# A change to a kernel

A Trainium2 kernel in raw Bass for eight cores. Each change is traced through the code before it is run; then its result is given, and at the end why.

## The inputs

From the reference program:

~~~python
kernel_name = 'mk_seq_preln_d1_jaxref_1024_8058e7'
def setup_inputs(seed: int = 0):
    np.random.seed(seed)
    _w = jnp.asarray
    def _L0_attn_setup():
        import jax, jax.numpy as jnp
        import numpy as np
        import math
        HIDDEN = 1024
        HEADS = 16
        HEAD_DIM = HIDDEN // HEADS
        NUM_FEATURES = 64
        B, N = (4, 4096)
        def _feature_map(x, rf):
            proj = jnp.einsum('bhnd,fd->bhnf', x, rf) / jnp.sqrt(jnp.float32(NUM_FEATURES))
            norm = jnp.linalg.norm(x, axis=-1, keepdims=True)
            return jnp.exp(proj - norm)
        key = jax.random.key(seed)
        ks = jax.random.split(key, 5)
        x = jax.random.normal(ks[0], (B, N, HIDDEN), dtype=jnp.float32)
        w_qkv = jax.random.normal(ks[1], (3 * HIDDEN, HIDDEN), dtype=jnp.float32) / math.sqrt(HIDDEN)
        w_out = jax.random.normal(ks[2], (HIDDEN, HIDDEN), dtype=jnp.float32) / math.sqrt(HIDDEN)
        b_out = jnp.zeros((HIDDEN,), dtype=jnp.float32)
        random_features = jax.random.normal(ks[3], (NUM_FEATURES, HEAD_DIM), dtype=jnp.float32)
        return {'x': x, 'w_qkv': w_qkv, 'w_out': w_out, 'b_out': b_out, 'random_features': random_features}
    _L0_attn_in = _L0_attn_setup()
    def _L0_ffn_setup():
        import jax, jax.numpy as jnp
        import numpy as np
        HIDDEN = 1024
        INTER = 4096
        key = jax.random.key(seed)
        k1, k2, k3, k4, k5 = jax.random.split(key, 5)
        hidden_states = jax.random.normal(k1, (4, 2048, HIDDEN), dtype=jnp.float32)
        W1 = jax.random.normal(k2, (HIDDEN, INTER), dtype=jnp.float32) * (1.0 / np.sqrt(HIDDEN))
        b1 = jax.random.normal(k3, (INTER,), dtype=jnp.float32) * 0.02
        W2 = jax.random.normal(k4, (INTER, HIDDEN), dtype=jnp.float32) * (1.0 / np.sqrt(INTER))
        b2 = jax.random.normal(k5, (HIDDEN,), dtype=jnp.float32) * 0.02
        return {'hidden_states': hidden_states, 'W1': W1, 'b1': b1, 'W2': W2, 'b2': b2}
    _L0_ffn_in = _L0_ffn_setup()
    _d = {
        "L0_attn_x": _L0_attn_in["x"],
        "L0_attn_w_qkv": _L0_attn_in["w_qkv"],
        "L0_attn_w_out": _L0_attn_in["w_out"],
        "L0_attn_b_out": _L0_attn_in["b_out"],
        "L0_attn_random_features": _L0_attn_in["random_features"],
        "L0_ffn_W1": _L0_ffn_in["W1"],
        "L0_ffn_b1": _L0_ffn_in["b1"],
        "L0_ffn_W2": _L0_ffn_in["W2"],
        "L0_ffn_b2": _L0_ffn_in["b2"],
    }
    _x0 = _d["L0_attn_x"]
    _d["L0_attn_x"] = jax.random.normal(jax.random.fold_in(jax.random.key(seed), 1), (8, 2048, 1024), dtype=_x0.dtype)
    del _x0
    return _d
~~~

## The kernel

This version passes the check below. Parts that the changes do not touch are left out, as marked.

~~~python
import math
import numpy as np
from contextlib import ExitStack
import concourse.bass as bass
import concourse.mybir as mybir
from concourse.bass_utils import run_bass_kernel_spmd
F32 = mybir.dt.float32
BF16 = mybir.dt.bfloat16
AF = mybir.ActivationFunctionType
OP = mybir.AluOpType
NCORES = 8
D = 1024
T = 2048
INTER = 4096
NT = T // 128
NC = 4
def build_nc():
    nc = bass.Bass("TRN2", target_bir_lowering=False)
    x_h = nc.dram_tensor("x", [T, D], F32, kind="ExternalInput").ap()
    wq_h = nc.dram_tensor("wq", [128, 8 * 1024], F32, kind="ExternalInput").ap()
    wk_h = nc.dram_tensor("wk", [128, 8 * 1024], F32, kind="ExternalInput").ap()
    wv_h = nc.dram_tensor("wv", [128, 8 * 1024], F32, kind="ExternalInput").ap()
    wo_h = nc.dram_tensor("wo", [128, 8 * 1024], F32, kind="ExternalInput").ap()
    w1_h = nc.dram_tensor("w1", [128, 8 * 4096], F32, kind="ExternalInput").ap()
    w2_h = nc.dram_tensor("w2", [128, 32 * 1024], F32, kind="ExternalInput").ap()
    id_h = nc.dram_tensor("ident", [128, 128], F32, kind="ExternalInput").ap()
    rf2_h = nc.dram_tensor("rf2", [128, 128], F32, kind="ExternalInput").ap()
    obk_h = nc.dram_tensor("obk", [128, 128], F32, kind="ExternalInput").ap()
    nqw_h = nc.dram_tensor("nqw", [128, 64], F32, kind="ExternalInput").ap()
    exp_h = nc.dram_tensor("expf", [128, 1024], F32, kind="ExternalInput").ap()
    bout_h = nc.dram_tensor("bout", [128, 1024], F32, kind="ExternalInput").ap()
    b1_h = nc.dram_tensor("b1", [128, 32], F32, kind="ExternalInput").ap()
    b2_h = nc.dram_tensor("b2", [128, 1024], F32, kind="ExternalInput").ap()
    out_h = nc.dram_tensor("out", [T, D], F32, kind="ExternalOutput").ap()
    es = ExitStack()
    with es:
        def sbuf(n, sh, dt, stack=es):
            return stack.enter_context(nc.sbuf_tensor(n, sh, dt))
        def sem(n):
            return es.enter_context(nc.semaphore(n))
        xr = sbuf("xr", [128, NT * 1024], F32)
        uT = sbuf("uT", [128, NC * 4096], BF16)
        cst = sbuf("cst", [128, 4], F32)
        b1s = sbuf("b1_sb", [128, 32], F32)
        bias = sbuf("bias_rows", [128, 1024], F32)
        ident = sbuf("ident_bf", [128, 128], BF16)
        rf2b = sbuf("rf2_bf", [128, 128], BF16)
        obkb = sbuf("obk_bf", [128, 128], BF16)
        onec = sbuf("onec_bf", [128, 8], BF16)
        nqwb = sbuf("nqw_bf", [128, 64], BF16)
        expfb = sbuf("expf_bf", [128, 1024], BF16)
        ssb = sbuf("s_sb", [128, 8], F32)
        bnst = [sbuf(f"bnst{i}", [128, 12], F32) for i in range(2)]
        mv = sbuf("mv", [128, 2 * 32], F32)
        lnv = sbuf("lnv", [128, 32], F32)
        rstd = sbuf("rstd", [128, 32], F32)
        nkl = sbuf("nkl", [128, 64], F32)
        nk = [sbuf(f"nk{i}", [128, 64], F32) for i in range(NC)]
# ... lines 59 to 69 left out
        esx = ExitStack()
        wkb = sbuf("wk_bf", [128, 8192], BF16, esx)
        wvb = sbuf("wv_bf", [128, 8192], BF16, esx)
        esx.close()
        esx = ExitStack()
        qp = [sbuf(f"qp{i}", [128, 4096], BF16, esx) for i in range(2)]
        kvb = sbuf("KV_bf", [128, 1024], BF16, esx)
        scols = sbuf("s_cols", [128, 256], BF16, esx)
        rE = sbuf("rE", [128, 512], F32, esx)
        rL = sbuf("rL", [128, 512], F32, esx)
        rRb = sbuf("rRb", [128, 512], BF16, esx)
        esx.close()
        w2c = [sbuf(f"w2_c{i}", [128, 4096], BF16) for i in range(2)]
# ... lines 83 to 85 left out
        kqb = sbuf("ksq_b", [128, 4096], BF16, esy)
        esy.close()
        w2a = [sbuf(f"w2_a{i}", [128, 4096], BF16) for i in range(2)]
        esz = ExitStack()
        kpre = [sbuf(f"kpre{i}", [128, 1024], F32, esz) for i in range(2)]
        kp = [sbuf(f"kp{i}", [128, 1024], BF16, esz) for i in range(2)]
        vb = [sbuf(f"v{i}", [128, 1024], BF16, esz) for i in range(2)]
        esz.close()
        w1a = [sbuf(f"w1_a{i}", [128, 4096], BF16) for i in range(2)]
        kb, kq = [kb0, kb1, kb2, kb3], [kqa, kqb]
        q_c, sqq = kb3, kqb
        h = [wqb, h_odd]
        W1s = [w1a, [wob[:, 0:4096], wob[:, 4096:8192]]]
        W2s = [w2a, w2c]
        esp = ExitStack()
        Tb = [esp.enter_context(nc.psum_tensor(f"T{i}", [128, 1024], BF16)) for i in range(8)]
        esp.close()
        PP = [es.enter_context(nc.psum_tensor(f"P{i}", [128, 1024], F32)) for i in range(4)]
        def bank(i):
            return PP[i // 2][:, (i % 2) * 512:(i % 2 + 1) * 512]
        TBK = [2 + n % 2 for n in range(16)] + [0, 1, 6, 7] * 3 + [6, 7, 0, 1]
# ... lines 107 to 110 left out
        m_wv = [sem(f"wv_in{i}") for i in range(2)]
        m_wq = [sem(f"wq_in{i}") for i in range(2)]
        m_wo = [sem(f"wo_in{i}") for i in range(2)]
        m_w1 = [sem(f"w1_in{i}") for i in range(8)]
        m_w2 = [sem(f"w2_in{i}") for i in range(8)]
        m_out = sem("out_done")
        p_t, p_k, p_nk, p_v, p_p, p_kv, p_ks = [
            sem("pe_" + n) for n in ("tr", "k", "nk", "v", "projk", "kv", "ksum")]
        p_q, p_pj, p_nq, p_den, p_rb, p_m, p_wo, p_h, p_o = [
            sem("pe_" + n) for n in ("q", "projq", "nq", "den", "rb", "m", "wo", "h", "o")]
        a_lnv, a_rs, a_ut, a_k, a_nkl, a_nk, a_kp, a_v, a_kvb, a_q, a_qp, a_rl, a_re, a_rE, a_rn, a_rr, a_m, a_h = [
            sem("act_" + n) for n in ("lnv", "rstd", "uT", "k", "nkl", "nk", "kp", "v", "kvb", "q", "qp", "rl",
                                      "re", "rE", "rn", "rr", "m", "h")]
        a_warm = sem("act_table")
        d_id = sem("dve_ident")
        d_init, d_bn, d_mv, d_u, d_sk, d_kpre, d_ss, d_kz, d_kvb, d_sc, d_sq, d_rD, d_qs, d_m, d_x, d_o = [
            sem("dve_" + n) for n in ("init", "bn", "mv", "u", "sqk", "kpre", "ksum", "kvzero", "kvb", "scols",
                                      "sqq", "rD", "qs", "m", "x", "o")]
        g_u = sem("pool_u")
        d_b1, d_b2 = sem("dve_bout"), sem("dve_b2")
        N_INIT = 4
        def xt(g):
            return xr[:, g * 1024:(g + 1) * 1024]
        def sp_prog(s):
            def xload(g):
                s.dma_start(out=xt(g), in_=x_h[g * 128:(g + 1) * 128, :]).then_inc(m_x[g], 16)
# ... lines 137 to 149 left out
            for n in range(15):
                s.wait_ge(d_o, 48 + n + 1)
                s.dma_start(out=out_h[n * 128:(n + 1) * 128, :], in_=xt(n)).then_inc(m_out, 16)
            for r in range(2):
                s.wait_ge(d_o, 64 + r)
                s.dma_start(out=out_h[15 * 128:16 * 128, r * 512:(r + 1) * 512],
                            in_=xr[:, 15 * 1024 + r * 512:15 * 1024 + (r + 1) * 512]).then_inc(m_out, 16)
            s.wait_ge(m_out, 17 * 16)
        def pool_prog(g):
            def load(out, in_, s):
                g.dma_start(out=out, in_=in_).then_inc(s, 16)
            g.wait_ge(m_x[0], 16)
            for j in range(8):
                load(wkb[:, j * 1024:(j + 1) * 1024], wk_h[:, j * 1024:(j + 1) * 1024], m_wk[j])
                if j == 3:
                    for n in range(2):
                        g.wait_ge(a_rs, n + 1)
                        g.tensor_scalar(out=ub[n][:], in0=xt(n), scalar1=mv[:, 2 * n:2 * n + 1],
                                        scalar2=rstd[:, n:n + 1], op0=OP.subtract, op1=OP.mult).then_inc(g_u, 1)
            load(obkb[:], obk_h, m_ob)
            load(rf2b[:], rf2_h, m_rf)
# ... lines 171 to 174 left out
            load(nqwb[:], nqw_h, m_nw)
            g.wait_ge(p_nk, 3)
            load(wqb[:, 4096:8192], wq_h[:, 4096:8192], m_wq[1])
            g.wait_ge(p_p, 8)
            for i in range(2):
                load(wob[:, i * 4096:(i + 1) * 4096], wo_h[:, i * 4096:(i + 1) * 4096], m_wo[i])
            g.wait_ge(p_p, 12)
            load(wqb[:, 0:4096], wq_h[:, 0:4096], m_wq[0])
            def w1(i, dst):
                load(dst, w1_h[:, i * 4096:(i + 1) * 4096], m_w1[i])
            def w2(i, dst):
                load(dst, w2_h[:, i * 4096:(i + 1) * 4096], m_w2[i])
            g.wait_ge(p_ks, 16)
            for i in range(2):
                w1(i, W1s[0][i][:])
            g.wait_ge(p_pj, 32)
            g.wait_ge(p_nq, 4)
            for i in range(2):
                w2(i, W2s[0][i][:])
# ... lines 194 to 204 left out
        def pe_prog(t):
            free = {}
            def take(*banks):
                for b in banks:
                    for s, v in free.get(b, ()):
                        t.wait_ge(s, v)
            def tr(n):
                b = TBK[n]
                take(b)
                if n < 2:
                    t.wait_ge(g_u, n + 1)
                else:
                    t.wait_ge(d_u, n - 1)
                for dc in range(8):
                    ins = t.transpose(Tb[b][:, dc * 128:(dc + 1) * 128], ub[n % 2][:, dc * 128:(dc + 1) * 128],
                                      ident[:])
                ins.then_inc(p_t, 1)
                free[b] = [(a_ut, n + 1)]
            def kgroup(c, j):
                b = j % 2
                take(b)
                if c == 0:
                    t.wait_ge(m_wk[j], 16)
                if j == 0:
                    t.wait_ge(a_ut, 4 * c + 4)
                for dc in range(8):
                    ins = t.matmul(bank(b), wkb[:, (j * 8 + dc) * 128:(j * 8 + dc + 1) * 128],
                                   uT[:, c * 4096 + dc * 512:c * 4096 + (dc + 1) * 512], start=dc == 0, stop=dc == 7)
                ins.then_inc(p_k, 1)
                free[b] = [(a_k, c * 8 + j + 1)]
            def nkprod(c, b):
                take(b)
                if c == 0:
                    t.wait_ge(m_ob, 16)
                t.wait_ge(d_sk, c * 8 + 8)
                for s4 in range(4):
                    for j in range(8):
                        ins = t.matmul(bank(b)[:, s4 * 16:(s4 + 1) * 16],
                                       kq[c % 2][:, j * 512 + s4 * 128:j * 512 + (s4 + 1) * 128],
                                       obkb[:, 16 * j:16 * (j + 1)], start=j == 0, stop=j == 7)
                ins.then_inc(p_nk, 1)
                free[b] = [(a_nkl, c + 1)]
            def vprod(g):
                c, s4 = g // 4, g % 4
                for r in range(2):
                    b = 4 + r
                    take(b)
                    for dc in range(8):
                        if g == 0 and r == 0 and dc % 4 == 0:
                            t.wait_ge(m_wv[dc // 4], 16)
                        ins = t.matmul(bank(b), uT[:, c * 4096 + dc * 512 + s4 * 128:
                                                   c * 4096 + dc * 512 + (s4 + 1) * 128],
                                       wvb[:, dc * 1024 + r * 512:dc * 1024 + (r + 1) * 512],
                                       start=dc == 0, stop=dc == 7)
                    ins.then_inc(p_v, 1)
                    free[b] = [(a_v, 2 * g + r + 1)]
            def projk(g):
                c, s4 = g // 4, g % 4
                take(2, 3)
                if g == 0:
                    t.wait_ge(m_rf, 16)
                t.wait_ge(a_k, c * 8 + 8)
                for p in range(8):
                    ins = t.matmul(PP[1][:, p * 128:(p + 1) * 128],
                                   kb[c][:, p * 512 + s4 * 128:p * 512 + (s4 + 1) * 128], rf2b[:],
                                   start=True, stop=True)
                ins.then_inc(p_p, 1)
                free[2] = free[3] = [(d_kpre, g + 1)]
            def kvks(g, b):
                t.wait_ge(a_kp, g + 1)
                t.wait_ge(a_v, 2 * g + 2)
                for p in range(8):
                    ins = t.matmul(PP[3][:, p * 128:(p + 1) * 128], vb[g % 2][:, p * 128:(p + 1) * 128],
                                   kp[g % 2][:, p * 128:(p + 1) * 128],
                                   start=g == 0 and p % 4 == 0, stop=g == NT - 1, skip_group_check=True)
                ins.then_inc(p_kv, 1)
                take(b)
                for p in range(8):
                    ins = t.matmul(bank(b)[:, p:p + 1], kp[g % 2][:, p * 128:(p + 1) * 128], onec[:, 0:1],
                                   start=True, stop=True)
                ins.then_inc(p_ks, 1)
                free[b] = [(d_ss, g + 1)]
            def kstage(c):
                for j in range(8):
                    kgroup(c, j)
                    if c >= 1 and j == 1:
                        nkprod(c - 1, 4)
                    if c == 0:
                        if j in (3, 5, 7):
                            tr(4 + (3, 5, 7).index(j))
                        if j == 7:
                            tr(7)
                    elif c < 3 and j % 2 == 1:
                        tr(4 * (c + 1) + j // 2)
            def sstage(c):
                for s4 in range(4):
                    g = 4 * c + s4
                    vprod(g)
                    if g == 0:
                        nkprod(3, 0)
                    projk(g)
                    if g > 0:
                        kvks(g - 1, 1)
            def projq(c, p):
                b = 2 + p % 2
                take(b)
                t.wait_ge(a_q, c * 8 + p + 1)
                t.matmul(bank(b), rf2b[:], q_c[:, p * 512:(p + 1) * 512], start=True, stop=True).then_inc(p_pj, 1)
                free[b] = [(a_qp, c * 8 + p + 1)]
            def nqprod(c):
                take(2)
                if c == 0:
                    t.wait_ge(m_nw, 16)
                t.wait_ge(d_sq, c * 8 + 8)
                for a in range(2):
                    for i in range(4):
                        p = 2 * i + a
                        ins = t.matmul(bank(2)[32 * i:32 * (i + 1), :], nqwb[:, 32 * a:32 * (a + 1)],
                                       sqq[:, p * 512:(p + 1) * 512], start=a == 0, stop=a == 1,
                                       tile_position=(0, 32 * i))
                ins.then_inc(p_nq, 1)
                free[2] = [(a_rl, c + 1)]
            def den(c):
                take(3)
                t.wait_ge(a_qp, c * 8 + 8)
                if c == 0:
                    t.wait_ge(d_sc, 4)
                for a in range(2):
                    for i in range(4):
                        p = 2 * i + a
                        ins = t.matmul(bank(3)[32 * i:32 * (i + 1), :], scols[:, 32 * p:32 * (p + 1)],
                                       qp[c % 2][:, p * 512:(p + 1) * 512], start=a == 0, stop=a == 1,
                                       tile_position=(0, 32 * i))
                ins.then_inc(p_den, 1)
                free[3] = [(d_rD, c + 1)]
            def rb(c, p):
                b = 4 + p % 2
                take(b)
                if p == 0:
                    if c == 0:
                        t.wait_ge(m_ex, 16)
                    t.wait_ge(a_rr, c + 1)
                t.matmul(bank(b), expfb[:, p * 128:(p + 1) * 128], rRb[:], start=True, stop=True).then_inc(p_rb, 1)
                free[b] = [(d_qs, c * 8 + p + 1)]
            def mprod(p):
                take(6, 7)
                if p == 0:
                    t.wait_ge(a_kvb, 1)
                    t.wait_ge(d_kvb, 1)
                if p % 4 == 0:
                    t.wait_ge(m_wo[p // 4], 16)
                for r in range(2):
                    ins = t.matmul(bank(6 + r), kvb[:, p * 128:(p + 1) * 128],
                                   wob[:, p * 1024 + r * 512:p * 1024 + (r + 1) * 512], start=True, stop=True)
                ins.then_inc(p_m, 1)
                free[6] = free[7] = [(a_m, p + 1), (d_m, p + 1)]
            def wo(g, lo):
                c, s4 = g // 4, g % 4
                take(lo, lo + 1)
                if s4 == 0:
                    t.wait_ge(d_qs, c * 8 + 8)
                    if c == 0:
                        t.wait_ge(a_m, 8)
                        t.wait_ge(d_m, 8)
                for p in range(8):
                    for r in range(2):
                        ins = t.matmul(bank(lo + r), qp[c % 2][:, p * 512 + s4 * 128:p * 512 + (s4 + 1) * 128],
                                       wob[:, p * 1024 + r * 512:p * 1024 + (r + 1) * 512], start=p == 0, stop=p == 7)
                ins.then_inc(p_wo, 1)
                free[lo] = free[lo + 1] = [(d_x, g + 1)]
            def qstage(c):
                for j in range(8):
                    b = j % 2
                    take(b)
                    if c == 0 and j % 4 == 0:
                        t.wait_ge(m_wq[j // 4], 16)
                    for dc in range(8):
                        ins = t.matmul(bank(b), wqb[:, (j * 8 + dc) * 128:(j * 8 + dc + 1) * 128],
                                       uT[:, c * 4096 + dc * 512:c * 4096 + (dc + 1) * 512],
                                       start=dc == 0, stop=dc == 7)
                    ins.then_inc(p_q, 1)
                    free[b] = [(a_q, c * 8 + j + 1)]
                    if j > 0:
                        projq(c, j - 1)
                    if c == 0:
                        if j == 0:
                            kvks(NT - 1, 4)
                            free[6] = free[7] = [(a_kvb, 1), (d_kvb, 1)]
                        if j >= 3:
                            mprod(j - 3)
                    elif c == 1:
                        if j == 0:
                            den(0)
                        if j < 3:
                            mprod(5 + j)
                        if j >= 4:
                            rb(0, 2 * (j - 4))
                            rb(0, 2 * (j - 4) + 1)
                    else:
                        if j in (2, 3):
                            tr(16 + 4 * (c - 2) + j)
                        if 3 <= j <= 6:
                            rb(c - 1, 2 * (j - 3))
                            rb(c - 1, 2 * (j - 3) + 1)
                if c < 2:
                    projq(c, 7)
                    nqprod(c)
            def wostage(c):
                for s4 in range(4):
                    wo(4 * c + s4, 4 + 2 * (s4 % 2))
                    if s4 == 0 and c > 0:
                        projq(c + 1, 7)
                        nqprod(c + 1)
                    if s4 == 1:
                        den(c + 1)
                    if s4 >= 2:
                        tr(16 + 4 * c + s4 - 2)
            def ffn1(gp, th, ic):
                lo = 2 * (ic % 2)
                take(lo, lo + 1)
                if ic % 4 == 0:
                    t.wait_ge(m_w1[2 * gp + ic // 4], 16)
                    if gp == 0 and ic == 0:
                        t.wait_ge(a_ut, 16 + 8 * (th + 1))
                w = W1s[gp % 2][ic // 4]
                for dc in range(8):
                    for r in range(2):
                        ch = 2 * th + r
                        ins = t.matmul(bank(lo + r), w[:, (ic % 4) * 1024 + dc * 128:(ic % 4) * 1024 + (dc + 1) * 128],
                                       uT[:, ch * 4096 + dc * 512:ch * 4096 + (dc + 1) * 512],
                                       start=dc == 0, stop=dc == 7)
                ins.then_inc(p_h, 1)
                free[lo] = free[lo + 1] = [(a_h, (gp * 2 + th) * 8 + ic + 1)]
            def ffn2(gp, th, s8):
# ... lines 439 to 441 left out
                if s8 == 0:
                    for i in range(2):
                        t.wait_ge(m_w2[2 * gp + i], 16)
                    t.wait_ge(a_h, blk * 8 + 7)
                order = [(r, i) for r in range(2) for i in range(8)] if last else \
                        [(r, i) for i in range(8) for r in range(2)]
                take(lo, lo + 1)
                for r, i in order:
                    if s8 == 0 and i == 7:
                        t.wait_ge(a_h, blk * 8 + 8)
                    ins = t.matmul(bank(lo + r), h[blk % 2][:, i * 1024 + s8 * 128:i * 1024 + (s8 + 1) * 128],
                                   W2s[gp % 2][i // 4][:, (i % 4) * 1024 + r * 512:(i % 4) * 1024 + (r + 1) * 512],
# ... lines 454 to 492 left out
        def act_prog(s):
            def ln(n):
                s.wait_ge(d_mv, n + 1)
                s.activation(out=lnv[:, n:n + 1], in_=mv[:, 2 * n + 1:2 * n + 2], func=AF.Ln,
                             bias=cst[:, 0:1]).then_inc(a_lnv, 1)
                s.wait_ge(a_lnv, n + 1)
                s.activation(out=rstd[:, n:n + 1], in_=lnv[:, n:n + 1], func=AF.Exp, scale=-0.5).then_inc(a_rs, 1)
            def ut(n):
                c, s4 = (n % 16) // 4, n % 4
                s.wait_ge(p_t, n + 1)
                s.copy(out=uT[:, c * 4096:(c + 1) * 4096].rearrange("p (d t) -> p d t", d=8)[:, :, s4 * 128:
                                                                                              (s4 + 1) * 128],
                       in_=Tb[TBK[n]].ap().rearrange("p (d t) -> p d t", d=8)).then_inc(a_ut, 1)
            def kcopy(c, j):
                s.wait_ge(p_k, c * 8 + j + 1)
                s.copy(out=kb[c][:, j * 512:(j + 1) * 512], in_=bank(j % 2)).then_inc(a_k, 1)
            def nkrows(c):
                s.wait_ge(p_nk, c + 1)
                if c > 0:
                    s.wait_ge(a_nk, c)
                s.activation(out=nkl[:], in_=bank(4 if c < 3 else 0)[:, 0:64], func=AF.Ln).then_inc(a_nkl, 1)
                s.wait_ge(a_nkl, c + 1)
                s.activation(out=nk[c][:], in_=nkl[:], func=AF.Exp, scale=0.5).then_inc(a_nk, 1)
            def kstage(c):
                n0 = 4 * (c + 1)
                for j in range(8):
                    kcopy(c, j)
                    if c == 0:
                        if j == 0:
                            ln(4)
                        elif j == 3:
                            ln(5)
                            ut(4)
                        elif j == 5:
                            ln(6)
                            ut(5)
                        elif j == 6:
                            ln(7)
                        elif j == 7:
                            ut(6)
                            ut(7)
                        continue
                    if j == 1:
                        nkrows(c - 1)
                    if c < 3:
                        if j in (0, 1, 3, 5):
                            ln(n0 + (0, 1, 3, 5).index(j))
                        if j in (2, 4, 6, 7):
                            ut(n0 + (2, 4, 6, 7).index(j))
            def sstage(c):
                for s4 in range(4):
                    g = 4 * c + s4
                    for r in range(2):
                        s.wait_ge(p_v, 2 * g + r + 1)
                        if g >= 2:
                            s.wait_ge(p_kv, g - 1)
                        s.copy(out=vb[g % 2][:, r * 512:(r + 1) * 512], in_=bank(4 + r)).then_inc(a_v, 1)
                    if g == 0:
                        nkrows(3)
                    s.wait_ge(d_kpre, g + 1)
                    if g >= 2:
                        s.wait_ge(p_ks, g - 1)
                    s.activation(out=kp[g % 2][:], in_=kpre[g % 2][:], func=AF.Exp).then_inc(a_kp, 1)
            def qcopy(c, j):
                s.wait_ge(p_q, c * 8 + j + 1)
                s.copy(out=q_c[:, j * 512:(j + 1) * 512], in_=bank(j % 2)).then_inc(a_q, 1)
            def qexp(c, p):
                s.wait_ge(p_pj, c * 8 + p + 1)
                s.activation(out=qp[c % 2][:, p * 512:(p + 1) * 512], in_=bank(2 + p % 2), func=AF.Exp,
                             scale=0.125).then_inc(a_qp, 1)
            def mcopy(p):
                s.wait_ge(p_m, p + 1)
                s.copy(out=wob[:, p * 1024:p * 1024 + 512], in_=bank(6)).then_inc(a_m, 1)
            def rows(c):
                s.wait_ge(p_nq, c + 1)
                if c > 0:
                    s.wait_ge(a_rn, c)
                s.activation(out=rE[:], in_=bank(2), func=AF.Ln).then_inc(a_rl, 1)
                s.wait_ge(a_rl, c + 1)
                s.activation(out=rL[:], in_=rE[:], func=AF.Exp, scale=0.5).then_inc(a_re, 1)
                s.wait_ge(a_re, c + 1)
                s.activation(out=rE[:], in_=rL[:], func=AF.Exp, bias=cst[:, 1:2]).then_inc(a_rE, 1)
            def recip(c):
                s.wait_ge(d_rD, c + 1)
                s.activation(out=rL[:], in_=rE[:], func=AF.Ln).then_inc(a_rn, 1)
                s.wait_ge(a_rn, c + 1)
                if c > 0:
                    s.wait_ge(p_rb, 8 * c)
                s.activation(out=rRb[:], in_=rL[:], func=AF.Exp, scale=-1.0).then_inc(a_rr, 1)
            def qstage(c):
                for j in range(8):
                    qcopy(c, j)
                    if c == 0 and j == 0:
                        s.wait_ge(p_kv, NT)
                        s.wait_ge(d_kz, 2)
                        s.copy(out=kvb[0:64, :].rearrange("p (a f) -> p a f", a=8)[:, :, 0:64],
                               in_=PP[3][0:64, :].rearrange("p (a f) -> p a f", a=8)[:, :, 0:64]).then_inc(a_kvb, 1)
                    if c == 1 and j == 0:
                        rows(0)
                    if c >= 2 and j == 0:
                        ln(16 + 4 * (c - 2) + 3)
                    if j > 0:
                        qexp(c, j - 1)
                    if c == 0 and j >= 3:
                        mcopy(j - 3)
                    if c == 1 and j < 3:
                        mcopy(5 + j)
                    if c == 1 and j == 1:
                        recip(0)
                    if c >= 2 and j in (2, 3):
                        ut(16 + 4 * (c - 2) + j)
                if c < 2:
                    qexp(c, 7)
            def wostage(c):
                n0 = 16 + 4 * c
                if c > 0:
                    qexp(c + 1, 7)
                rows(c + 1)
                ln(n0)
                ln(n0 + 1)
                recip(c + 1)
                ut(n0)
                ln(n0 + 2)
                ut(n0 + 1)
            def hidden(gp, th, ic):
                blk = 2 * gp + th
                s.wait_ge(p_h, blk * 8 + ic + 1)
                if blk >= 2 and ic == 0:
                    s.wait_ge(p_o, (blk - 1) * 8)
                i = 8 * gp + ic
                s.activation(out=h[blk % 2][:, ic * 1024:(ic + 1) * 1024], in_=PP[ic % 2][:], func=AF.Relu,
                             bias=b1s[:, i:i + 1]).then_inc(a_h, 1)
            s.dma_start(out=bias[:, 0:128], in_=id_h).then_inc(m_id, 16)
            s.wait_ge(d_init, N_INIT)
            s.activation(out=lnv[:, 31:32], in_=cst[:, 0:1], func=AF.Ln).then_inc(a_warm, 1)
            ln(0)
            ln(1)
# ... lines 630 to 667 left out
        def dve_prog(v):
            def stats(n):
                x = xt(n % 16)
                if n < 16:
                    v.wait_ge(m_x[n], 16)
                else:
                    v.wait_ge(d_x, n - 16 + 1)
                if n >= 2:
                    v.wait_ge(d_mv, n - 1)
                for r in range(2):
                    v.bn_stats(bnst[n % 2][:, 6 * r:6 * (r + 1)], x[:, r * 512:(r + 1) * 512]).then_inc(d_bn, 1)
                v.wait_ge(d_bn, 2 * n + 2)
                v.bn_aggr(mv[:, 2 * n:2 * n + 2], bnst[n % 2].ap().rearrange("p (a b) -> p a b", a=2)
                          ).then_inc(d_mv, 1)
            def norm(n):
                v.wait_ge(a_rs, n + 1)
                if n >= 2:
                    v.wait_ge(p_t, n - 1)
                v.tensor_scalar(out=ub[n % 2][:], in0=xt(n % 16), scalar1=mv[:, 2 * n:2 * n + 1],
                                scalar2=rstd[:, n:n + 1], op0=OP.subtract, op1=OP.mult).then_inc(d_u, 1)
            def sqk(c, j):
                v.wait_ge(a_k, c * 8 + j + 1)
                src = kb[c][:, j * 512:(j + 1) * 512]
                v.tensor_mul(kq[c % 2][:, j * 512:(j + 1) * 512], src, src).then_inc(d_sk, 1)
            def ksum(g, b):
                v.wait_ge(p_ks, g + 1)
                if g > 0:
                    v.wait_ge(d_ss, g)
                v.tensor_add(ssb[:], ssb[:], bank(b)[:, 0:8]).then_inc(d_ss, 1)
            def kstage(c):
                n0 = 4 * (c + 1)
                if c == 0:
                    stats(4)
                    sqk(0, 0)
                    norm(4)
                    sqk(0, 1)
                    sqk(0, 2)
                    stats(5)
                    sqk(0, 3)
                    norm(5)
                    sqk(0, 4)
                    stats(6)
                    sqk(0, 5)
                    norm(6)
                    stats(7)
                    sqk(0, 6)
                    norm(7)
                    sqk(0, 7)
                    return
                for j in range(8):
                    if c < 3 and j == 0:
                        stats(n0)
                    sqk(c, j)
                    if c < 3:
                        if j in (0, 2, 4, 5):
                            i = (0, 2, 4, 5).index(j)
                            norm(n0 + i)
                            if i < 3:
                                stats(n0 + i + 1)
            def sstage(c):
                for s4 in range(4):
                    g = 4 * c + s4
                    v.wait_ge(p_p, g + 1)
                    v.wait_ge(a_nk, c + 1)
                    if g >= 2:
                        v.wait_ge(a_kp, g - 1)
                    v.scalar_tensor_tensor(
                        out=kpre[g % 2].ap().rearrange("p (a f) -> p a f", a=16),
                        in0=PP[1].ap().rearrange("p (a f) -> p a f", a=16), scalar=0.125,
                        in1=nk[c][:, s4 * 16:(s4 + 1) * 16][:, :, None].broadcast_to([128, 16, 64]),
                        op0=OP.mult, op1=OP.subtract).then_inc(d_kpre, 1)
                    if g > 0:
                        ksum(g - 1, 1)
                    if g == 0:
                        v.wait_ge(m_bo, 16)
                    v.tensor_add(xt(g), xt(g), bias[:]).then_inc(d_b1, 1)
            def sqq_(c, j):
                v.wait_ge(a_q, c * 8 + j + 1)
                src = q_c[:, j * 512:(j + 1) * 512]
                v.tensor_mul(sqq[:, j * 512:(j + 1) * 512], src, src).then_inc(d_sq, 1)
            def mcopy(p):
                v.wait_ge(p_m, p + 1)
                v.tensor_copy(wob[:, p * 1024 + 512:(p + 1) * 1024], bank(7)).then_inc(d_m, 1)
            def denom(c):
                v.wait_ge(p_den, c + 1)
                v.wait_ge(a_rE, c + 1)
                v.tensor_add(rE[:], rE[:], bank(3)).then_inc(d_rD, 1)
            def qscale(c, p):
                v.wait_ge(p_rb, c * 8 + p + 1)
                f = qp[c % 2][:, p * 512:(p + 1) * 512]
                v.tensor_mul(f, bank(4 + p % 2), f).then_inc(d_qs, 1)
            def resid(g, lo):
                v.wait_ge(p_wo, g + 1)
                v.wait_ge(d_b1, g + 1)
                v.tensor_add(xt(g), xt(g), PP[lo // 2][:]).then_inc(d_x, 1)
            def qstage(c):
                if c == 0:
                    v.wait_ge(p_v, 2 * NT)
                    v.memset(kvb[:], 0.0).then_inc(d_kz, 1)
                    v.memset(scols[:], 0.0).then_inc(d_kz, 1)
                for j in range(8):
                    sqq_(c, j)
                    if c == 0:
                        if j == 0:
                            v.wait_ge(p_kv, NT)
                            v.wait_ge(d_kz, 2)
                            v.tensor_copy(kvb[64:128, :].rearrange("p (a f) -> p a f", a=8)[:, :, 64:128],
                                          PP[3][64:128, :].rearrange("p (a f) -> p a f", a=8)[:, :, 64:128]
                                          ).then_inc(d_kvb, 1)
                            ksum(NT - 1, 4)
                            v.wait_ge(d_ss, NT)
                            sc_v = scols.ap().rearrange("p (i a r h) -> p i a r h", i=4, a=2, r=8)
                            for a in range(2):
                                for u in range(2):
                                    lo = 64 * u
                                    src = ssb[lo:lo + 64, :].rearrange("p (i a) -> p i a", a=2)[:, :, a:a + 1]
                                    v.tensor_copy(sc_v[lo:lo + 64, :, a, :, 2 * a + u],
                                                  src.broadcast_to([64, 4, 8])).then_inc(d_sc, 1)
                        if j >= 3:
                            mcopy(j - 3)
                    elif c == 1:
                        if j == 0:
                            denom(0)
                        if j < 3:
                            mcopy(5 + j)
                        if j >= 4:
                            qscale(0, 2 * (j - 4))
                            qscale(0, 2 * (j - 4) + 1)
                    else:
                        if j < 2:
                            norm(16 + 4 * (c - 2) + 2 + j)
                        if 3 <= j <= 6:
                            qscale(c - 1, 2 * (j - 3))
                            qscale(c - 1, 2 * (j - 3) + 1)
# ... lines 802 to 814 left out
            def accum(blk, s8):
                g = (blk % 2) * 8 + s8
                lo = 6 if s8 % 2 == 0 else 4
                if blk < 2:
                    v.wait_ge(d_x, g + 1)
                elif blk < 4:
                    v.wait_ge(d_b2, g + 1)
                else:
                    v.wait_ge(d_o, (blk - 2) * 8 + s8 + 1)
                if blk == 7 and s8 == 7:
                    for r in range(2):
                        v.wait_ge(p_o, blk * 8 + s8 + 1 + r)
                        x = xr[:, g * 1024 + r * 512:g * 1024 + (r + 1) * 512]
                        v.tensor_add(x, x, bank(lo + r)).then_inc(d_o, 1)
                else:
                    v.wait_ge(p_o, blk * 8 + s8 + 1)
                    v.tensor_add(xt(g), xt(g), PP[lo // 2][:]).then_inc(d_o, 1)
            v.memset(cst[:, 0:1], 1e-5).then_inc(d_init, 1)
            v.memset(cst[:, 1:2], math.log(1e-6)).then_inc(d_init, 1)
            v.memset(onec[:], 1.0).then_inc(d_init, 1)
            v.memset(ssb[:], 0.0).then_inc(d_init, 1)
            stats(0)
            v.wait_ge(m_id, 16)
            v.tensor_copy(ident[:], bias[:, 0:128]).then_inc(d_id, 1)
            stats(1)
            stats(2)
            stats(3)
            norm(2)
            norm(3)
            v.wait_ge(d_init, N_INIT)
            for c in range(NC):
                kstage(c)
# ... lines 847 to 868 left out
            for blk in range(8):
                if blk == 2:
                    v.wait_ge(m_b2, 16)
                    for g in range(NT):
                        v.wait_ge(d_o, g + 1)
                        v.tensor_add(xt(g), xt(g), bias[:]).then_inc(d_b2, 1)
                for s8 in range(8):
# ... lines 876 to 894 left out
    def blocks(w):
        return np.ascontiguousarray(w.reshape(8, 128, 8, 128).transpose(3, 0, 2, 1).reshape(128, 8192))
# ... lines 897 to 934 left out
~~~

## The check

Each version is built for the chip and then run in the instruction-level simulator with its race detector on. The run must end, and the outputs must be finite and agree with the reference within bounds. A version can fail by a data race, a semaphore race, a deadlock, NaN or inf, wrong values, a read of memory that it has not written, or a refusal by the build. The simulator fills memory that was never written with NaN and refuses most reads of bytes that still belong to an earlier tile.

## Change 1, to the kernel above

~~~diff
--- before.py
+++ after.py
@@ -46,10 +46,8 @@
         ident = sbuf("ident_bf", [128, 128], BF16)
         rf2b = sbuf("rf2_bf", [128, 128], BF16)
         obkb = sbuf("obk_bf", [128, 128], BF16)
-        onec = sbuf("onec_bf", [128, 8], BF16)
         nqwb = sbuf("nqw_bf", [128, 64], BF16)
         expfb = sbuf("expf_bf", [128, 1024], BF16)
-        ssb = sbuf("s_sb", [128, 8], F32)
         bnst = [sbuf(f"bnst{i}", [128, 12], F32) for i in range(2)]
         mv = sbuf("mv", [128, 2 * 32], F32)
         lnv = sbuf("lnv", [128, 32], F32)
@@ -73,6 +71,7 @@
         esx.close()
         esx = ExitStack()
         qp = [sbuf(f"qp{i}", [128, 4096], BF16, esx) for i in range(2)]
+        kvt = sbuf("KV_f", [128, 1024], BF16, esx)
         kvb = sbuf("KV_bf", [128, 1024], BF16, esx)
         scols = sbuf("s_cols", [128, 256], BF16, esx)
         rE = sbuf("rE", [128, 512], F32, esx)
@@ -89,7 +88,7 @@
         esz = ExitStack()
         kpre = [sbuf(f"kpre{i}", [128, 1024], F32, esz) for i in range(2)]
         kp = [sbuf(f"kp{i}", [128, 1024], BF16, esz) for i in range(2)]
-        vb = [sbuf(f"v{i}", [128, 1024], BF16, esz) for i in range(2)]
+        vb = [sbuf(f"v{i}", [128, 16 * 66], BF16, esz) for i in range(2)]
         esz.close()
         w1a = [sbuf(f"w1_a{i}", [128, 4096], BF16) for i in range(2)]
         kb, kq = [kb0, kb1, kb2, kb3], [kqa, kqb]
@@ -114,17 +113,17 @@
         m_w1 = [sem(f"w1_in{i}") for i in range(8)]
         m_w2 = [sem(f"w2_in{i}") for i in range(8)]
         m_out = sem("out_done")
-        p_t, p_k, p_nk, p_v, p_p, p_kv, p_ks = [
-            sem("pe_" + n) for n in ("tr", "k", "nk", "v", "projk", "kv", "ksum")]
+        p_t, p_k, p_nk, p_v, p_p, p_kv, p_kvt = [
+            sem("pe_" + n) for n in ("tr", "k", "nk", "v", "projk", "kv", "kvtr")]
         p_q, p_pj, p_nq, p_den, p_rb, p_m, p_wo, p_h, p_o = [
             sem("pe_" + n) for n in ("q", "projq", "nq", "den", "rb", "m", "wo", "h", "o")]
-        a_lnv, a_rs, a_ut, a_k, a_nkl, a_nk, a_kp, a_v, a_kvb, a_q, a_qp, a_rl, a_re, a_rE, a_rn, a_rr, a_m, a_h = [
-            sem("act_" + n) for n in ("lnv", "rstd", "uT", "k", "nkl", "nk", "kp", "v", "kvb", "q", "qp", "rl",
+        a_lnv, a_rs, a_ut, a_k, a_nkl, a_nk, a_kp, a_v, a_kvt, a_kvb, a_q, a_qp, a_rl, a_re, a_rE, a_rn, a_rr, a_m, a_h = [
+            sem("act_" + n) for n in ("lnv", "rstd", "uT", "k", "nkl", "nk", "kp", "v", "kvt", "kvb", "q", "qp", "rl",
                                       "re", "rE", "rn", "rr", "m", "h")]
         a_warm = sem("act_table")
         d_id = sem("dve_ident")
-        d_init, d_bn, d_mv, d_u, d_sk, d_kpre, d_ss, d_kz, d_kvb, d_sc, d_sq, d_rD, d_qs, d_m, d_x, d_o = [
-            sem("dve_" + n) for n in ("init", "bn", "mv", "u", "sqk", "kpre", "ksum", "kvzero", "kvb", "scols",
+        d_init, d_bn, d_mv, d_u, d_sk, d_kpre, d_kz, d_kvt, d_sc, d_sq, d_rD, d_qs, d_m, d_x, d_o = [
+            sem("dve_" + n) for n in ("init", "bn", "mv", "u", "sqk", "kpre", "kvzero", "kvt", "scols",
                                       "sqq", "rD", "qs", "m", "x", "o")]
         g_u = sem("pool_u")
         d_b1, d_b2 = sem("dve_bout"), sem("dve_b2")
@@ -184,7 +183,7 @@
                 load(dst, w1_h[:, i * 4096:(i + 1) * 4096], m_w1[i])
             def w2(i, dst):
                 load(dst, w2_h[:, i * 4096:(i + 1) * 4096], m_w2[i])
-            g.wait_ge(p_ks, 16)
+            g.wait_ge(p_kv, 16)
             for i in range(2):
                 w1(i, W1s[0][i][:])
             g.wait_ge(p_pj, 32)
@@ -270,20 +269,25 @@
                                    start=True, stop=True)
                 ins.then_inc(p_p, 1)
                 free[2] = free[3] = [(d_kpre, g + 1)]
-            def kvks(g, b):
+            def kvsum(g):
                 t.wait_ge(a_kp, g + 1)
                 t.wait_ge(a_v, 2 * g + 2)
                 for p in range(8):
-                    ins = t.matmul(PP[3][:, p * 128:(p + 1) * 128], vb[g % 2][:, p * 128:(p + 1) * 128],
-                                   kp[g % 2][:, p * 128:(p + 1) * 128],
-                                   start=g == 0 and p % 4 == 0, stop=g == NT - 1, skip_group_check=True)
+                    for u in range(2):
+                        ins = t.matmul(PP[3][64 * u:64 * (u + 1), p * 128:p * 128 + 65],
+                                       kp[g % 2][:, p * 128 + 64 * u:p * 128 + 64 * (u + 1)],
+                                       vb[g % 2][:, (2 * p + u) * 66:(2 * p + u) * 66 + 65],
+                                       start=g == 0 and p % 4 == 0, stop=g == NT - 1, skip_group_check=True,
+                                       tile_position=(0, 64 * u))
                 ins.then_inc(p_kv, 1)
-                take(b)
+            def kvturn():
+                take(4)
+                t.wait_ge(a_kvt, 1)
+                t.wait_ge(d_kvt, 1)
                 for p in range(8):
-                    ins = t.matmul(bank(b)[:, p:p + 1], kp[g % 2][:, p * 128:(p + 1) * 128], onec[:, 0:1],
-                                   start=True, stop=True)
-                ins.then_inc(p_ks, 1)
-                free[b] = [(d_ss, g + 1)]
+                    ins = t.transpose(Tb[4][:, p * 128:(p + 1) * 128], kvt[:, p * 128:(p + 1) * 128], ident[:])
+                ins.then_inc(p_kvt, 1)
+                free[4] = [(a_kvb, 1)]
             def kstage(c):
                 for j in range(8):
                     kgroup(c, j)
@@ -304,7 +308,7 @@
                         nkprod(3, 0)
                     projk(g)
                     if g > 0:
-                        kvks(g - 1, 1)
+                        kvsum(g - 1)
             def projq(c, p):
                 b = 2 + p % 2
                 take(b)
@@ -350,7 +354,6 @@
                 take(6, 7)
                 if p == 0:
                     t.wait_ge(a_kvb, 1)
-                    t.wait_ge(d_kvb, 1)
                 if p % 4 == 0:
                     t.wait_ge(m_wo[p // 4], 16)
                 for r in range(2):
@@ -388,8 +391,10 @@
                         projq(c, j - 1)
                     if c == 0:
                         if j == 0:
-                            kvks(NT - 1, 4)
-                            free[6] = free[7] = [(a_kvb, 1), (d_kvb, 1)]
+                            kvsum(NT - 1)
+                            free[6] = free[7] = [(a_kvt, 1), (d_kvt, 1), (d_sc, 4)]
+                        if j == 2:
+                            kvturn()
                         if j >= 3:
                             mprod(j - 3)
                     elif c == 1:
@@ -546,12 +551,13 @@
                         s.wait_ge(p_v, 2 * g + r + 1)
                         if g >= 2:
                             s.wait_ge(p_kv, g - 1)
-                        s.copy(out=vb[g % 2][:, r * 512:(r + 1) * 512], in_=bank(4 + r)).then_inc(a_v, 1)
+                        s.copy(out=vb[g % 2].ap().rearrange("p (h f) -> p h f", h=16)[:, 8 * r:8 * (r + 1), 0:64],
+                               in_=bank(4 + r).rearrange("p (h f) -> p h f", h=8)).then_inc(a_v, 1)
                     if g == 0:
                         nkrows(3)
                     s.wait_ge(d_kpre, g + 1)
                     if g >= 2:
-                        s.wait_ge(p_ks, g - 1)
+                        s.wait_ge(p_kv, g - 1)
                     s.activation(out=kp[g % 2][:], in_=kpre[g % 2][:], func=AF.Exp).then_inc(a_kp, 1)
             def qcopy(c, j):
                 s.wait_ge(p_q, c * 8 + j + 1)
@@ -585,8 +591,11 @@
                     if c == 0 and j == 0:
                         s.wait_ge(p_kv, NT)
                         s.wait_ge(d_kz, 2)
-                        s.copy(out=kvb[0:64, :].rearrange("p (a f) -> p a f", a=8)[:, :, 0:64],
-                               in_=PP[3][0:64, :].rearrange("p (a f) -> p a f", a=8)[:, :, 0:64]).then_inc(a_kvb, 1)
+                        s.copy(out=kvt[0:64, :].rearrange("p (a f) -> p a f", a=8)[:, :, 0:64],
+                               in_=PP[3][0:64, :].rearrange("p (a f) -> p a f", a=8)[:, :, 0:64]).then_inc(a_kvt, 1)
+                    if c == 0 and j == 2:
+                        s.wait_ge(p_kvt, 1)
+                        s.copy(out=kvb[:], in_=Tb[4][:]).then_inc(a_kvb, 1)
                     if c == 1 and j == 0:
                         rows(0)
                     if c >= 2 and j == 0:
@@ -689,11 +698,6 @@
                 v.wait_ge(a_k, c * 8 + j + 1)
                 src = kb[c][:, j * 512:(j + 1) * 512]
                 v.tensor_mul(kq[c % 2][:, j * 512:(j + 1) * 512], src, src).then_inc(d_sk, 1)
-            def ksum(g, b):
-                v.wait_ge(p_ks, g + 1)
-                if g > 0:
-                    v.wait_ge(d_ss, g)
-                v.tensor_add(ssb[:], ssb[:], bank(b)[:, 0:8]).then_inc(d_ss, 1)
             def kstage(c):
                 n0 = 4 * (c + 1)
                 if c == 0:
@@ -736,8 +740,6 @@
                         in0=PP[1].ap().rearrange("p (a f) -> p a f", a=16), scalar=0.125,
                         in1=nk[c][:, s4 * 16:(s4 + 1) * 16][:, :, None].broadcast_to([128, 16, 64]),
                         op0=OP.mult, op1=OP.subtract).then_inc(d_kpre, 1)
-                    if g > 0:
-                        ksum(g - 1, 1)
                     if g == 0:
                         v.wait_ge(m_bo, 16)
                     v.tensor_add(xt(g), xt(g), bias[:]).then_inc(d_b1, 1)
@@ -763,7 +765,7 @@
             def qstage(c):
                 if c == 0:
                     v.wait_ge(p_v, 2 * NT)
-                    v.memset(kvb[:], 0.0).then_inc(d_kz, 1)
+                    v.memset(kvt[:], 0.0).then_inc(d_kz, 1)
                     v.memset(scols[:], 0.0).then_inc(d_kz, 1)
                 for j in range(8):
                     sqq_(c, j)
@@ -771,16 +773,14 @@
                         if j == 0:
                             v.wait_ge(p_kv, NT)
                             v.wait_ge(d_kz, 2)
-                            v.tensor_copy(kvb[64:128, :].rearrange("p (a f) -> p a f", a=8)[:, :, 64:128],
-                                          PP[3][64:128, :].rearrange("p (a f) -> p a f", a=8)[:, :, 64:128]
-                                          ).then_inc(d_kvb, 1)
-                            ksum(NT - 1, 4)
-                            v.wait_ge(d_ss, NT)
+                            v.tensor_copy(kvt[64:128, :].rearrange("p (a f) -> p a f", a=8)[:, :, 64:128],
+                                          PP[3][64:128, :].rearrange("p (a f) -> p a f", a=8)[:, :, 0:64]
+                                          ).then_inc(d_kvt, 1)
                             sc_v = scols.ap().rearrange("p (i a r h) -> p i a r h", i=4, a=2, r=8)
                             for a in range(2):
                                 for u in range(2):
                                     lo = 64 * u
-                                    src = ssb[lo:lo + 64, :].rearrange("p (i a) -> p i a", a=2)[:, :, a:a + 1]
+                                    src = PP[3][lo:lo + 64, :].rearrange("p (i a f) -> p i a f", i=4, a=2)[:, :, a, 64:65]
                                     v.tensor_copy(sc_v[lo:lo + 64, :, a, :, 2 * a + u],
                                                   src.broadcast_to([64, 4, 8])).then_inc(d_sc, 1)
                         if j >= 3:
@@ -831,8 +831,8 @@
                     v.tensor_add(xt(g), xt(g), PP[lo // 2][:]).then_inc(d_o, 1)
             v.memset(cst[:, 0:1], 1e-5).then_inc(d_init, 1)
             v.memset(cst[:, 1:2], math.log(1e-6)).then_inc(d_init, 1)
-            v.memset(onec[:], 1.0).then_inc(d_init, 1)
-            v.memset(ssb[:], 0.0).then_inc(d_init, 1)
+            for i in range(2):
+                v.memset(vb[i].ap().rearrange("p (h f) -> p h f", h=16)[:, :, 64:65], 1.0).then_inc(d_init, 1)
             stats(0)
             v.wait_ge(m_id, 16)
             v.tensor_copy(ident[:], bias[:, 0:128]).then_inc(d_id, 1)
~~~

### Trace

1. Hunks in order.
- `onec`, `ssb` go.
- `kvt` [128,1024] BF16 enters the group with `qp`, `kvb`.
- `vb` widens from 1024 to 16·66 columns.
- Semaphores: `p_ks` becomes `p_kvt`; `a_kvt` is new; `d_ss`, `d_kvb` go; `d_kvt` is new.
- Pool's W1 gate becomes `p_kv` 16.
- `kvks` becomes `kvsum` (banks 6, 7) plus `kvturn` (bank 4).
- `mprod` drops its `d_kvb` wait; `free[6]`, `free[7]` change.
- ACT: strided `vb` copy, `kp` gate on `p_kv`, `kvt` half copy, `kvb` copy from `Tb[4]`.
- DVE: `ksum` goes, `kvt` memset and half copy, `scols` read from `PP[3]`, ones in `vb` at init.

2. Names and counts. The `p_` list has 7 names on each side, the `a_` list 19 and 19, the `d_` list 15 and 15. `N_INIT = 4`: two `cst` memsets plus two `vb` memsets give 4, so `s.wait_ge(d_init, N_INIT)` is still met exactly. No printed line still uses a removed name.

3. Space. `esz` was 8192 + 4096 + 4096 = 16384 bytes, the size of `w1a`; now `vb` takes 2·2112 = 4224, so the region peaks 128 bytes higher while 48 bytes left earlier. Net growth is about 80 bytes. The printed small and large tiles before `esx` sum to 107424. Lines 59 to 69 are left out; their names suggest `ub`, `wqb`, `wob`, about 36864. The weight group adds 32768, the pair closed by `esy` 16384 and `esz` 16384, near 209824 before the change. Against about 208 KiB that leaves about 3 KiB, though the hidden lines make this an estimate. Group two is 16384 + 2048 + 2048 + 512 + 2048 + 2048 + 1024 = 26112, below the 32768 of `wkb` and `wvb`, so it raises no peak.

4. Does `kvt` overwrite live weights? It starts 16384 bytes into the group, on `wvb`. Its memset follows `v.wait_ge(p_v, 2 * NT)`, that is 32, after the last `vprod`. `kvb`, shifted by 2048, is first written after `p_kvt`, which PE raises later still.

5. Ones column. The memset writes element 64 of each 66; the ACT copy writes 0:64; `kvsum` reads 65 elements from `(2p+u)*66`, thus 0..64. Element 65 is neither written nor read. DVE's ones reach PE through `d_init` 4 (ACT waits) and then `a_v`, which `kvsum` awaits. The ones survive all 16 trips because the copies skip column 64.

6. `kvsum`, g = 0: p = 0, u = 0 writes partitions 0–63, columns 0–64 with start; u = 1 does the same on 64–127 at `tile_position=(0, 64)`. The Trainium skill's PSUM page says a start clears bits over the bank and the quadrants written, so u = 0 clears quadrants 0, 1 and u = 1 clears 2, 3. p = 1 at columns 128–192 has no start and finds clear bits, so it overwrites. p = 4 starts bank 7. g = 7 and g = 15 add. Largest column 7·128 + 64 = 960 stays in bank 7. Stationary is 128×64, moving 128×65, output 64×65: consistent, and column tiles may share a bank.

7. Slot reuse. At g = 2 ACT waits `p_kv` 1, which is `kvsum(0)`, the last reader of slot 0 of both `vb` and `kp`. PE issues `kvsum(g-1)` after `projk(g)`; `kvsum(0)` needs `a_kp` 1 and `a_v` 2, neither of which waits on g = 2. At the end Pool waits `p_kv` 16, the last read of `kp` and `vb`, before W1 covers them. Count 16 is reached by `kvsum(NT - 1)` in `qstage(0)`, j = 0.

8. Values. Before, `kvb` held [d, f] blocks; `kvsum` yields [f, d]. ACT puts u = 0 into columns 0:64, DVE takes `[:, :, 0:64]` for u = 1 into columns 64:128, with zeros elsewhere from the memset under `d_kz` 2. The transpose of each 128 block gives [d, f] block-diagonal again. `ident`, `kvt` and `Tb[4]` are all BF16. `kvb` is fully written from 1024 columns.

9. `scols`: `(i a f)` gives f = 128, so `[:, :, a, 64:65]` is column (2i + a)·128 + 64, the sum for p = 2i + a on partitions 64u. Shape [64,4,1] broadcasts to [64,4,8], as the target slice. The old `ssb` column index was the same p.

10. Deadlock at j = 2? PE issues the q group, `projq(0,1)` (needs `a_q` 2), then `kvturn`, needing `a_v` 31 on bank 4, `a_kvt` 1 and `d_kvt` 1. ACT raises `a_kvt` at its j = 0, before `qcopy(0,1)`; DVE raises `d_kvt` at j = 0. ACT at j = 2 runs `qcopy(0,2)` on `p_q` 3, issued before `kvturn`, then waits `p_kvt`. No cycle. `mprod(0)` at j = 3 takes `a_kvt`, `d_kvt`, `d_sc` 4 and waits `a_kvb` 1, all raised without it.

11. Bank handover. `free[4] = [(a_kvb, 1)]` holds `rb(0, 0)` off until ACT has read bank 4. Bank 1, formerly used for key sums, keeps `a_k` 32 from `kgroup(3,7)`, which `qstage(0)` j = 1 takes. Banks 6 and 7 are not rewritten until the four `scols` copies are done.

12. Two readers of banks 6, 7? ACT's `kvt` copy reads partitions 0–63. DVE first reads 64–127, other quadrants, but its u = 0 `scols` copies read partitions 0–63 of `PP[3]` with no wait on `a_kvt`. Nothing orders them. The Trainium skill's PSUM page warns that ScalarE and VectorE reads of one bank and quadrant in the same cycle collide. Both starts hang on `p_kv` 16; DVE first copies 512 elements, about (120 + 512)/0.96 = 658 ns, while ACT's 512 cost about (172 + 512)/1.2 = 570 ns, so a simultaneous access is unlikely but not excluded. The bytes are read only, so no value in a memory-order sense depends on the order. Whether the check counts two unordered reads as a bank conflict is not settled by the code.

13. Forecast. Writes, reads, counts and layouts all close. The riskiest new access is the `scols` read of `PP[3]`; against PE's later write it is closed by `(d_sc, 4)` in `free[6]`, and against ACT it is a read beside a read. A pass is expected, with a bank conflict as the main alternative.

Verdict before the run: it passes the check (chance of passing: 69 in 100).

### Result

The version failed with a data race.

~~~text
PsumBankConflict: PSUM bank conflict (core 0): DVE READ(P3) and the earlier Activation READ(P3) both use PSUM bank 6, partitions 0-31, and nothing orders them: the earlier instruction is Activation instruction #140 and engine DVE is only synchronized with Activation instructions through #139.
Prior Instruction I-5139 : ACT TensorCopy out=[dt.bfloat16@KV_f_set:[[1024, 64], [128, 8], [1, 64]]] in=[dt.float32@P3_set:[[1024, 64], [128, 8], [1, 64]]]  update:S[act_kvt]++1
Current Instruction I-5858 : DVE TensorCopy out=[dt.bfloat16@s_cols_set:[[256, 64], [64, 4], [4, 8]]] in=[dt.float32@P3_set+64:[[1024, 64], [256, 4], [0, 8]]]  update:S[dve_scols]++1
~~~

## Trying a fix

Step 12 found it: DVE's `scols` copy (I-5858) and ACT's `kvt` copy (#140, I-5139) read bank 6, partitions 0-31, unordered; DVE is synchronized through #139. The `scols` loop needs `a_kvt` 1 before its first read, leaving the quadrant-separate half copies free.

~~~diff
--- before.py
+++ after.py
@@ -777,4 +777,5 @@
                                           PP[3][64:128, :].rearrange("p (a f) -> p a f", a=8)[:, :, 0:64]
                                           ).then_inc(d_kvt, 1)
+                            v.wait_ge(a_kvt, 1)
                             sc_v = scols.ap().rearrange("p (i a r h) -> p i a r h", i=4, a=2, r=8)
                             for a in range(2):
~~~

ACT raises `a_kvt` when its read ends, so all four `scols` reads follow it, in both banks. The new wait closes no cycle: ACT's copy needs `p_q` 1, `p_kv` 16 and `d_kz` 2, all raised without the held copies. No count or space changes. `(d_sc, 4)` still keeps PE off banks 6 and 7. The remaining risk is a fault hidden after this point, in `kvturn` or the overlays of left-out lines. Chance of passing: 91 in 100.

The patched version passed the check.

The run confirms that `v.wait_ge(a_kvt, 1)` clears the conflict and that nothing behind it fails the check; the patched version was not run on a chip. The wait cures the fault, since it stands before the u = 0 read that opens the loop. It gives up one overlap: the u = 1 copies, on partitions 64–127, wait too. Issuing them ahead of the wait would keep it.

## Why change 1 failed

The deciding rule is in the Trainium skill's PSUM page: two engines on one bank and quadrant at once collide, ScalarE read with VectorE read included and disjoint columns too, with error status and mostly wrong data for the readers. A chip is therefore exposed whenever the two overlap; that overlap was not run.

Before the change the engines' `kvb` half copies split `PP[3]` by partitions, 0–63 for ACT and 64–127 for DVE, and `scols` was built from `ssb` in SBUF.

The trace in hindsight. Step 12 found the exact pair and wrote "Nothing orders them", yet step 13 kept a bank conflict only as the main alternative to a pass. It argued from estimated durations that a simultaneous access is "unlikely", and said "Whether the check counts two unordered reads as a bank conflict is not settled by the code". The bank-collision rule covers reads against reads, and the check runs a race detector, which asks for an order and not for a timing. Its remark that no value "in a memory-order sense" depends on the order because the bytes are only read misleads too, since colliding reads can themselves return wrong data. Step 13's "against ACT it is a read beside a read" played it down for the same reason.

The durations prove nothing, because they do not fix when each engine starts.

Step 11 holds as far as it goes: `(d_sc, 4)` guards PE's later rewrite, and it says nothing of ACT. The `free` lists make PE wait; they do not order ACT's `kvt` copy against DVE's `scols` copies. The patched version supplies that missing order with a wait on DVE.

To carry over. When a change adds or moves a PSUM access, as here an operand moved from SBUF to a direct PSUM read, list every other engine touching that bank and 32-partition quadrant, reads included, and require an order by semaphore, direct or through a chain, between the new access and each of theirs.
